# A change to a kernel

A Trainium2 kernel in raw Bass. Each change is traced through the code before it is run; then its result is given, and at the end why.

## The inputs

The reference program's inputs, by name, type and shape:

~~~text
x: float32 [12500, 256]
src: int32 [200000]
dst: int32 [200000]
edge_attr_96: float32 [200000, 96]
L0_gnn_u: float32 [8, 64]
L0_gnn_W1: float32 [608, 1024]
L0_gnn_b1: float32 [1024]
L0_gnn_W2: float32 [1024, 256]
L0_gnn_b2: float32 [256]
L1_gnn_W1: float32 [256, 256]
L1_gnn_att_src1: float32 [4, 64]
L1_gnn_att_dst1: float32 [4, 64]
L1_gnn_b1: float32 [256]
L1_gnn_W2: float32 [256, 256]
L1_gnn_att_src2: float32 [1, 256]
L1_gnn_att_dst2: float32 [1, 256]
L1_gnn_b2: float32 [256]
~~~

## The kernel

This version passes the check below. Parts that the changes do not touch are left out, as marked.

~~~python
import numpy as np
from contextlib import ExitStack, contextmanager
import concourse.bass as bass
from concourse import mybir
F32 = mybir.dt.float32
BF16 = mybir.dt.bfloat16
I32 = mybir.dt.int32
ALU = mybir.AluOpType
ACT = mybir.ActivationFunctionType
AX = mybir.AxisListType
P = 128
XF = 256
EF = 96
BIG = 1e30
# ... lines 15 to 21 stand in the diff
ROW = XF + 8
class Shapes:
    def __init__(self, nodes, edges):
        self.N, self.E = nodes, edges
        self.NT = -(-nodes // (14 * P)) * 14
        self.NP = self.NT * P
        self.ET = -(-edges // (32 * P)) * 32
        self.EP = self.ET * P
# ... lines 30 to 36 stand in the diff
        self.n, self.size = len(earlier), size
# ... lines 38 to 43 stand in the diff
    used = []
    def sem(name):
        used.append(nc.alloc_semaphore(f"{tag}_{name}"))
        return used[-1]
    with ExitStack() as c:
        yield c, sem
    nc.clear_and_free_semaphores(used)
    nc.all_engine_barrier()
class Chain:
    def __init__(self, eng, sem):
        self.eng, self.sem, self.n = eng, sem, 0
    def mark(self, ins):
        ins.then_inc(self.sem, 1)
        self.n += 1
        return self.n
    def wait(self):
        self.eng.wait_ge(self.sem, self.n)
    def __call__(self, ins):
        self.mark(ins)
        self.wait()
def attention(nc, s, layer, H, keep, dr, io):
    EA = s.EA
    W = XF + 2 * H
    V = XF + H
    D = XF // H
    HP = H * P
    groups = s.groups
    last = groups[-1]
    table, rows_out, first = dr[f"table{layer}"], dr[f"sums{layer}"], dr[f"first{layer}"]
# ... lines 73 to 79 stand in the diff
        GH = GROUP * H
        zf = sb("zf_", [P, GH + H])
        carried_w = sb("carried_w_", [P, H])
        ends = sb("ends_", [P, 2, 2 * H])
        totals = sb("totals_", [P, PARTS, PD * (1 + GROUP)])
        mask = sb("mask_", [P, 2, PD * (1 + GROUP)])
        diag = sb("diag_", [P, H, P])
        flows = sb("flows_", [P, H, P])
        flowsT = sb("flowsT_", [P, H, P])
        top = sb("top_", [P, H])
        new = sb("new_", [P, H])
        old = sb("old_", [P, H])
        fix = sb("fix_", [P, ROW])
        turned = [pb(f"turned{i}_", 3 * 512) for i in range(2)]
        pB, pT = pb("pB_"), pb("pT_")
        pO = turned[0][:, 0:512]
        leaky = pB[:, 0:GROUP * H].rearrange("p (k h) -> p k h", h=H)
# ... lines 97 to 103 stand in the diff
        gath_in = [sem(f"gath_in{i}") for i in range(SLOTS)]
        stored = [sem(f"stored{i}") for i in range(SLOTS)]
        own_in, first_in, nat_in = sem("own_in"), sem("first_in"), sem("nat_in")
        ready, ends_ready, ends_spread, prepared = sem("ready"), sem("ends_ready"), sem("ends_spread"), sem("prepared")
        vec, zf_ready, w_ready = sem("vec_"), sem("zf_ready"), sem("w_ready")
        masked, summed, rowed = sem("masked"), sem("summed"), sem("rowed")
        tops_ready, tops_spread, fix_in, exponents, flows_ready = (sem(n) for n in ("tops_ready", "tops_spread", "fix_in", "exponents", "flows_ready"))
        flows_turned, flows_copied, carried, vec_t, fixed = (sem(n) for n in ("flows_turned", "flows_copied", "carried", "vec_t", "fixed"))
        block = c.enter_context(nc.Block())
        runs = lambda view: view.rearrange("(p e) -> p e", p=P)
        laid = lambda flat, size: flat[:, 0:PD * (1 + size)].rearrange("p (d k) -> p d k", k=1 + size)
        outv = rows_out.rearrange("(p e) f -> p (e f)", p=P)
        @block.sync
        def _(sp):
            if layer == 1:
                sp.dma_start(nat, runs(io["dst"][0:s.EAP])).then_inc(nat_in, 16)
                sp.dma_start(nat_prev, runs(io["dst_prev"][0:s.EAP])).then_inc(nat_in, 16)
            sp.wait_ge(keep["first_out"], 16 * s.NT * layer)
            sp.dma_start(ad[:, :, :].rearrange("p e h -> p (e h)"),
                         first[0:s.EAP, :].rearrange("(p e) h -> p (e h)", p=P)).then_inc(first_in, 16)
# ... lines 124 to 130 stand in the diff
                                 in_offset=bass.IndirectOffsetOnAxis(ap=keep["dst0"][:, 0:1], axis=0)).then_inc(own_in, 16)
# ... lines 132 to 143 stand in the diff
                p.wait_ge(stored[i], 16 * len(groups[i::SLOTS]))
            p.indirect_dma_start(out=fix[:, :], out_offset=None, in_=rows_out,
                                 in_offset=bass.IndirectOffsetOnAxis(ap=keep["head"][:, 0:1], axis=0)).then_inc(fix_in, 16)
            p.wait_ge(fixed, 1)
            p.indirect_dma_start(out=rows_out, out_offset=bass.IndirectOffsetOnAxis(ap=keep["head"][:, 0:1], axis=0),
                                 in_=fix[:, :], in_offset=None).then_inc(keep["sums_out"], 16)
        @block.tensor
        def _(pe):
            if layer == 1:
                pe.wait_ge(ends_ready, 1)
                pe.matmul(pB[:, 0:P], keep["ones"][:, :], diag[:, 0, :], start=True, stop=True).then_inc(ends_spread, 1)
            pe.wait_ge(tops_ready, 1)
            pe.matmul(pB[:, 0:HP], keep["ones"][:, :], diag[:, :, :].rearrange("p h q -> p (h q)"),
                      start=True, stop=True).then_inc(tops_spread, 1)
            pe.wait_ge(flows_ready, 2)
            for h in range(H):
                mm = pe.transpose(pT[:, h * P:(h + 1) * P], flows[:, h, :], keep["ident"][:, :])
# ... lines 161 to 167 stand in the diff
                mm = pe.matmul(pO[:, XF + h:XF + h + 1], flowsT[:, h, :], run_ends[:, XF + h:XF + h + 1], start=True, stop=True,
                               skip_group_check=True)
            mm.then_inc(carried, 1)
        @block.scalar
        def _(a):
            def spread_mask(g):
                if g.n > 1:
                    a.wait_ge(summed, PARTS * (g.n - 1))
                held = keep["same"][:, g.first:g.end].unsqueeze(1).to_broadcast([P, PD, g.size])
                a.activation(laid(mask[:, g.n % 2, :], g.size)[:, :, 1:], held, ACT.Copy).then_inc(masked, 1)
            if layer == 1:
                a.wait_ge(prepared, 1)
            spread_mask(groups[0])
            for g in groups:
                a.wait_ge(zf_ready, g.n + 1)
                both = GH + H if g.n else GH
                a.activation(pT[:, 0:both], zf[:, 0:both], ACT.Exp).then_inc(w_ready, 1)
                if g is not last:
# ... lines 186 to 192 stand in the diff
            a.wait_ge(exponents, 2)
            a.activation(flows[:, :, :], flows[:, :, :], ACT.Exp).then_inc(flows_ready, 1)
            a.activation(old[:, :], old[:, :], ACT.Exp).then_inc(flows_ready, 1)
            a.wait_ge(flows_turned, 1)
            a.activation(flowsT[:, :, :].rearrange("p h q -> p (h q)"), pT[:, 0:HP], ACT.Copy).then_inc(flows_copied, 1)
        @block.vector
        def _(v):
            link = Chain(v, vec)
            def prepare():
                chain = Chain(v, ready)
                same, off = keep["same"], keep["off"]
                v.wait_ge(nat_in, 32)
                chain(v.tensor_tensor(same[:, :], nat, nat_prev, ALU.is_equal))
                chain(v.tensor_copy(small[:, 0:1], nat[:, EA - 1:EA]))
                chain(v.tensor_scalar(diag[:, 0, :], keep["ident"][:, :], small[:, 0:1], None, ALU.mult))
                v.sem_inc(ends_ready, 1)
                chain(v.tensor_tensor_scan(lead[:, 1:EA], same[:, 1:EA], same[:, 1:EA], 1.0, ALU.mult, ALU.min))
                chain(v.tensor_reduce(small[:, 1:2], lead[:, 1:EA], AX.X, ALU.add))
                chain(v.scalar_tensor_tensor(out=keep["head"][:, :], in0=keep["pidx"][:, :], scalar=float(EA), in1=small[:, 1:2],
                                             op0=ALU.mult, op1=ALU.add))
                chain(v.memset(same[:, 0:1], 0.0))
                chain(v.tensor_scalar(off[:, 0:EA], same[:, :], -1.0, BIG, ALU.add, ALU.mult))
                chain(v.memset(off[:, EA:EA + 1], -BIG))
                chain(v.tensor_scalar(lower, keep["iota"][:, :], keep["pidx"][:, :], None, ALU.is_lt))
                chain(v.tensor_copy(small[:, 2:3], nat[:, 0:1]))
                v.wait_ge(ends_spread, 1)
                chain(v.scalar_tensor_tensor(out=keep["flow"][:, :], in0=pB[:, 0:P], scalar=small[:, 2:3], in1=lower,
                                             op0=ALU.is_equal, op1=ALU.mult))
                chain(v.tensor_scalar(keep["flow"][:, :], keep["flow"][:, :], -1.0, BIG, ALU.add, ALU.mult))
                v.sem_inc(prepared, 1)
            def destination_scores():
                v.wait_ge(first_in, 16)
                v.wait_ge(own_in, 16)
                link(v.tensor_copy(ad[:, 0, :], own[:, V:W]))
                for h in range(H):
                    link(v.tensor_tensor_scan(ad[:, :, h], keep["same"][:, :], ad[:, :, h], 0.0, ALU.mult, ALU.add))
            def weights_before(g):
                return ends[:, (g.n - 1) % 2, 0:H]
            def maxima_before(g):
# ... lines 232 to 238 stand in the diff
                v.wait_ge(gath_in[g.slot], g.landed)
                link(v.tensor_tensor(z[:, 0:n, :], here[:, :, XF:V], ad[:, g.first:g.end, :], ALU.add))
                link(v.scalar_tensor_tensor(out=leaky[:, 0:n, :], in0=z[:, 0:n, :], scalar=0.2, in1=z[:, 0:n, :],
                                            op0=ALU.mult, op1=ALU.max))
                for h in range(H):
                    start = maxima_before(g)[:, h:h + 1] if g.n else -BIG
                    ins = v.tensor_tensor_scan(fw[:, h, 0:n], off[:, g.first:g.end], leaky[:, 0:n, h], start, ALU.add, ALU.max)
                link(ins)
                for h in range(H):
                    ins = v.tensor_tensor_scan(here[:, ::-1, V + h], off[:, g.first + 1:g.end + 1][:, ::-1],
                                               fw[:, h, 0:n][:, ::-1], -BIG, ALU.add, ALU.max)
                link(ins)
                ins = v.tensor_tensor(zm[:, 0:n, :], leaky[:, 0:n, :], here[:, :, V:W], ALU.subtract)
                if g.n:
                    ins = v.scalar_tensor_tensor(out=fa, in0=maxima_before(g), scalar=off[:, g.first:g.first + 1],
                                                 in1=here[:, 0, V:W], op0=ALU.add, op1=ALU.subtract)
                ins.then_inc(zf_ready, 1)
            def carry_weights(g):
                v.wait_ge(w_ready, g.n + 1)
# ... lines 258 to 264 stand in the diff
                    start = carried_w[:, h:h + 1] if g.n else 0.0
                    v.tensor_tensor_scan(here[:, :, XF + h], keep["same"][:, g.first:g.end], weights[:, 0:g.size, h],
                                         start, ALU.mult, ALU.add)
            def turn(g, q):
                h = q * H // PARTS
                into = laid(turned[q % 2], g.size)
                if g.n:
                    size = groups[g.n - 1].size
# ... lines 273 to 279 stand in the diff
                if not q:
                    v.wait_ge(masked, g.n + 1)
                if g.n and q % 2 == 0:
                    v.wait_ge(rowed, 2 * (g.n - 1) + q // 2 + 1)
                n = PD * (1 + g.size)
                v.tensor_tensor_scan(totals[:, q, 0:n], mask[:, g.n % 2, 0:n], turned[q % 2][:, 0:n], 0.0,
                                     ALU.mult, ALU.add).then_inc(summed, 1)
            def running_sums(g):
                carried_at = carry_weights(g)
                first = turn(g, 0)
                sum_weights(g, carried_at)
                second = turn(g, 1)
# ... lines 292 to 298 stand in the diff
                add_up(g, 2, third)
                add_up(g, 3, fourth)
            if layer == 1:
                prepare()
            for i in range(2):
                v.memset(laid(mask[:, i, :], GROUP)[:, :, 0], 0.0)
            destination_scores()
            for g in groups:
                maxima(g)
# ... lines 308 to 314 stand in the diff
                                 keep["flow"][:, :].unsqueeze(1).to_broadcast([P, H, P]), ALU.add))
            done(v.tensor_reduce(top[:, :], flows[:, :, :], AX.X, ALU.max))
            v.wait_ge(fix_in, 16)
            done(v.tensor_tensor(new[:, :], fix[:, V:W], top[:, :], ALU.max))
            v.tensor_tensor(flows[:, :, :], flows[:, :, :], new[:, :].unsqueeze(2).to_broadcast([P, H, P]),
                            ALU.subtract).then_inc(exponents, 1)
            v.tensor_tensor(old[:, :], fix[:, V:W], new[:, :], ALU.subtract).then_inc(exponents, 1)
            v.wait_ge(exponents, 2)
            done(v.tensor_copy(fix[:, V:W], new[:, :]))
            v.wait_ge(flows_ready, 2)
            done(v.tensor_tensor(fix[:, 0:XF].rearrange("p (h d) -> p h d", h=H), fix[:, 0:XF].rearrange("p (h d) -> p h d", h=H),
                                 old[:, :].unsqueeze(2).to_broadcast([P, H, D]), ALU.mult))
            done(v.tensor_tensor(fix[:, XF:V], fix[:, XF:V], old[:, :], ALU.mult))
            v.wait_ge(carried, 1)
            v.tensor_tensor(fix[:, 0:V], fix[:, 0:V], pO[:, 0:V], ALU.add).then_inc(fixed, 1)
            v.wait_ge(fixed, 1)
class At:
    def __init__(self, turn, k, per=2):
        self.turn, self.k, self.per = turn, k, per
        self.n = turn * per + k
        self.par = k % 2
        self.slot = k % per
        self.half = turn + k // per
    def plus(self, d):
        return At(self.turn, self.k + d, self.per)
def steps(eng, first, loop_first, loop_end, end, step, per=2):
    for n in range(first, loop_first):
        step(At(0, n, per), n)
    turns = max(0, (loop_end - loop_first) // per)
    if turns:
        with eng.Fori(0, turns) as turn:
            for k in range(per):
                step(At(turn, loop_first + k, per), None)
    for n in range(loop_first + per * turns, end):
        step(At(0, n, per), n)
def edge_chains(nc, s, io, dr, keep):
    NT, NP, ET = s.NT, s.NP, s.ET
    JB = 14
    NBL = NT // JB
    COUNTS = 3
    EW = s.EP // P
    G = next(g for g in range(16, 0, -1) if EW % g == 0)
    GB = G // 2
    BW = EW // 2
    BLOCKS = s.EP // 2
    NS = s.NT // 2
    HID = io["w1"].shape[1]
    HC = HID // P
    GF = io["u"].shape[1]
    N2 = 2 * P
    XB = 3
    NG = EW // G
    BUFS = 3
    with stage(nc, "edge_chains") as (c, sem):
        sb = lambda n, sh, dt=F32: c.enter_context(nc.sbuf_tensor(n, sh, dt))
        last_all = sb("last_all", [P, ET])
        ea = sb("ea", [P, BUFS, G, EF])
        duo = sb("duo", [P, 2, 2, GB, EF])
        run = sb("run", [P, BUFS, GB, 2, EF])
        begin = sb("begin_e", [P, 2, EF])
        last_run = sb("last_run", [P, 2, EF])
        nat = sb("nat", [P, EW], I32)
        nat_prev = sb("nat_prev", [P, EW], I32)
        same = sb("same_e", [P, EW])
        joins = sb("joins", [P, BW])
        parts_off = sb("parts_off", [P, BW])
        cut = sb("cut_e", [P, 2])
        count_i = sb("count_i", [P, EW], I32)
        place = last_all[:, 0:EW]
        first_i = sb("first_i", [P, 1], I32)
        dummy_i = sb("dummy_i", [P, 1], I32)
        head = sb("head", [P, 1])
        none = sb("none_e", [P, 1])
        head_i = sb("head_i", [P, 1], I32)
        first_f = sb("first_f", [P, NT])
        half_i = sb("half_i", [P, 2, NT], I32)
        half = sb("half", [P, 2, NT])
        filled = sb("filled_e", [P, NT])
        at_row = sb("at_row", [P, NT])
        whole = sb("whole", [P, 2])
# ... lines 395 to 424 left out
        rows = sb("dst_rows", [P, 2, JB, P], I32)
# ... lines 426 to 451 left out
        stored = [sem(f"run_stored{i}") for i in range(BUFS)]
# ... lines 453 to 466 left out
        runv = dr["rows"][0:BLOCKS, :].rearrange("(p b) f -> p b f", p=P)
# ... lines 468 to 479 left out
        assert HEADS_AT < NG and PAIR == 2 and EW <= ET and G % 2 == 0
        @block.sync
        def _(sp):
# ... lines 483 to 497 left out
            for q in range(2):
                sp.dma_start(dr["rows"][BLOCKS + q * P:BLOCKS + (q + 1) * P, :],
                             begin[:, :, :].rearrange("p m f -> p (m f)")).then_inc(blank_out, 16)
            for g in range(NG):
                if g == NG - 1:
                    sp.wait_ge(chained, 2 * GB * g + GB)
                    sp.dma_start(runv[:, g * GB:g * GB + GB // 2, :], run[:, g % BUFS, 0:GB // 2, :, :]
                                 .rearrange("p b m f -> p b (m f)")).then_inc(stored[g % BUFS], 16)
                    sp.wait_ge(chained, 2 * GB * (g + 1))
                    sp.dma_start(runv[:, g * GB + GB // 2:(g + 1) * GB, :], run[:, g % BUFS, GB // 2:GB, :, :]
                                 .rearrange("p b m f -> p b (m f)")).then_inc(stored[g % BUFS], 16)
# ... lines 509 to 513 left out
                sp.dma_start(runv[:, g * GB:(g + 1) * GB, :],
                             run[:, g % BUFS, :, :, :].rearrange("p b m f -> p b (m f)")).then_inc(stored[g % BUFS], 16)
# ... lines 516 to 522 left out
            for i in range(BUFS):
                sp.wait_ge(stored[i], 16 * len(range(i, NG, BUFS)) + 16 * (i == LAST))
# ... lines 525 to 598 left out
        def _(g):
# ... lines 600 to 611 left out
            for b in range(NBL):
# ... lines 613 to 615 left out
                for q in range(JB):
                    g.indirect_dma_start(
                        out=rows[:, b % 2, q, :], out_offset=None, in_=tiles_of("dst"),
# ... lines 619 to 623 left out
            for i in range(BUFS):
                g.wait_ge(stored[i], 16 * len(range(i, NG, BUFS)) + 16 * (i == LAST))
            g.indirect_dma_start(out=fix[:, :, :].rearrange("p m f -> p (m f)"), out_offset=None, in_=dr["rows"],
                                 in_offset=bass.IndirectOffsetOnAxis(ap=head_i[:, 0:1], axis=0)).then_inc(fix_in, 16)
            g.wait_ge(fixed, 2)
            g.indirect_dma_start(out=dr["rows"], out_offset=bass.IndirectOffsetOnAxis(ap=head_i[:, 0:1], axis=0),
# ... lines 630 to 690 left out
        def _(v):
# ... lines 692 to 718 left out
            def whole_tiles(b):
                js = slice(b * JB, (b + 1) * JB)
                v.wait_ge(counted_act, JB * (b + 1))
                v.tensor_scalar(full_i[:, js], signs[:, js], 0.5, ET / 2, ALU.mult, ALU.add).then_inc(full_ready, 1)
            def edges_of_tile(b):
                js = slice(b * JB, (b + 1) * JB)
                v.wait_ge(rows_in[b % 2], 16 * JB * (b // 2 + 1))
                v.tensor_tensor(le[:, :, :], rows[:, b % 2, :, :], node[:, js].unsqueeze(2).to_broadcast([P, JB, P]),
# ... lines 727 to 730 left out
            def ends():
# ... lines 732 to 749 left out
            def blocks_of_nodes():
# ... lines 751 to 765 left out
                done(v.tensor_tensor(keep["first"][:, :], at_row[:, :], beyond[:, :], ALU.add))
# ... lines 767 to 771 left out
                done(v.tensor_tensor(lone[:, 0:2, :], lone[:, 0:2, :], filled[:, :].unsqueeze(1).to_broadcast([P, 2, NT]),
                                     ALU.mult))
                done(v.tensor_scalar(lone[:, 2:4, :], lone[:, 0:2, :], -1.0, BIG, ALU.add, ALU.mult))
            def heads_of_runs():
                link = Chain(v, headed)
                v.wait_ge(counted, 3)
                link(v.scalar_tensor_tensor(out=place[:, 1:EW], in0=same[:, 1:EW], scalar=float(EW), in1=count_i[:, 1:EW],
                                            op0=ALU.mult, op1=ALU.add))
                link(v.memset(place[:, 0:1], float(EW)))
                link(v.tensor_reduce(head[:, :], place[:, :], AX.X, ALU.min))
                link(v.tensor_scalar(whole[:, 0:1], head[:, :], float(EW), None, ALU.is_ge))
                link(v.tensor_scalar(head_i[:, :], head[:, :], float(EW), None, ALU.min))
                link(v.tensor_scalar(head_i[:, :], head_i[:, :], 1, None, ALU.arith_shift_right))
                link(v.tensor_copy(head[:, :], head_i[:, :]))
                link(v.scalar_tensor_tensor(out=none[:, :], in0=head[:, :], scalar=0.0, in1=dummy_i[:, :],
                                            op0=ALU.is_equal, op1=ALU.mult))
                link(v.tensor_tensor(head[:, :], head[:, :], first_i[:, :], ALU.add))
                link(v.tensor_tensor(head[:, :], head[:, :], none[:, :], ALU.max))
                link(v.tensor_copy(head_i[:, :], head[:, :]))
                v.sem_inc(heads, 1)
                link(v.tensor_tensor(whole[:, 0:1], whole[:, 0:1], same[:, 0:1], ALU.mult))
                link(v.tensor_scalar(whole[:, 1:2], whole[:, 0:1], -1.0, BIG, ALU.add, ALU.mult))
                for m in range(2):
                    link(v.tensor_copy(wide[:, m, :], whole[:, m:m + 1].to_broadcast([P, EF])))
                v.sem_inc(heads, 1)
            def between(g):
# ... lines 798 to 801 left out
                if g == END_AT:
                    ends()
# ... lines 804 to 821 left out
            for e in range(BW):
# ... lines 823 to 830 left out
                if k == 0:
                    v.wait_ge(paired, 2 * (g + 1))
                    if g >= BUFS:
                        v.wait_ge(stored[g % BUFS], 16 * (g // BUFS))
# ... lines 835 to 875 left out
def node_mlp(nc, s, io, dr, keep):
# ... lines 877 to 879 left out
    H = 4
# ... lines 881 to 883 left out
    R = 3 * EF - 2 * P
    EA = s.EA
    BACK = 6
    with stage(nc, "node_mlp") as (c, sem):
        sb = lambda n, sh, dt=F32: c.enter_context(nc.sbuf_tensor(n, sh, dt))
# ... lines 889 to 923 left out
        zeros = sb("zeros", [P, EA])
# ... lines 925 to 958 left out
        def all_steps(eng, step, first=-1):
            steps(eng, first, LOOP, LOOP_END, NS + 1, step)
        @block.sync
        def _(sp):
# ... lines 963 to 966 left out
            def step(at, n):
                if n is None or n + 2 < NS:
                    if n is None or n >= 0:
                        sp.wait_ge(res_ready, at.n + 1)
                    nxt = at.plus(2)
                    if n is None or n + 2 >= 1:
                        sp.dma_start(x[:, nxt.par, :, :], tile2(xv, nxt.n)).then_inc(x_in[nxt.par], 16)
                        if n is None or n + 2 >= 2:
# ... lines 975 to 977 left out
                if n is None or n >= 1:
# ... lines 979 to 984 left out
            sp.dma_start(b2[:, :], io["b2"].unsqueeze(0).to_broadcast([P, XF])).then_inc(b2_in, 16)
# ... lines 986 to 991 left out
            for h in range(H):
                sp.dma_start(first1[:, h * EA:(h + 1) * EA], zeros[:, :]).then_inc(zeros_out, 16)
# ... lines 994 to 1003 left out
        def _(g):
            def lone_edges(n):
                for t in range(2):
                    for i in range(2):
                        g.indirect_dma_start(
                            out=lone_ea[:, n % 2, t, i, :], out_offset=None, in_=io["ea"],
                            in_offset=bass.IndirectOffsetOnAxis(ap=keep["gather"][:, 1 + i, 2 * n + t:2 * n + t + 1], axis=0),
                        ).then_inc(agg_in[n % 2], 16)
            def last_pairs(n):
                for t in range(2):
                    g.indirect_dma_start(
                        out=agg[:, n % 2, t, :], out_offset=None, in_=dr["rows"],
                        in_offset=bass.IndirectOffsetOnAxis(ap=keep["gather"][:, 0, 2 * n + t:2 * n + t + 1], axis=0),
                    ).then_inc(agg_in[n % 2], 16)
            def scores_to_edges(n):
                for j in range(2 * n, 2 * n + 2):
                    g.wait_ge(ald_ready, j + 1)
                    g.indirect_dma_start(
                        out=dr["first1"], out_offset=bass.IndirectOffsetOnAxis(ap=keep["first"][:, j:j + 1], axis=0),
# ... lines 1023 to 1039 left out
        def _(pe):
            pe.wait_ge(w1_in, 16 * 5)
            def products(at, kk):
                for h in range(2):
                    cols = slice((2 * kk + h) * P, (2 * kk + h + 1) * P)
# ... lines 1045 to 1048 left out
            def step(at, n):
                nxt, prev = at.plus(1), at.plus(-1)
                mlp = n is None or 0 <= n < NS
                if mlp:
                    pe.wait_ge(t_copied, at.n + 2)
                    pe.wait_ge(m1_added, at.n * KK + 2)
                    for h in range(2):
                        for kk in range(KK):
                            rows = slice(kk * R, (kk + 1) * R)
                            pe.matmul(pM1[kk][:, h * N2:(h + 1) * N2], w1r[rows, h, :], fT[rows, at.par, 2, :],
# ... lines 1059 to 1061 left out
                if n is None or n >= 1:
# ... lines 1063 to 1071 left out
                if n is None or n + 1 < NS:
# ... lines 1073 to 1079 left out
                if n is None or n >= 1:
                    pe.wait_ge(gt_copied, prev.n + 2)
                if n is None or n + 1 < NS:
# ... lines 1083 to 1085 left out
                for t in range(2):
                    if n == 1 and t == 0:
                        pe.wait_ge(projected, 1)
                    if n is None or n >= 1:
# ... lines 1090 to 1106 left out
        def _(a):
# ... lines 1108 to 1119 left out
            def step(at, n):
                nxt, prev = at.plus(1), at.plus(-1)
                mlp = n is None or 0 <= n < NS
                if n is None or n >= 1:
                    roots(prev, 1)
                if n is None or n + 1 < NS:
                    roots(nxt, 0)
                if n is None or n >= 1:
# ... lines 1128 to 1131 left out
                if n is None or n + 1 < NS:
                    normal(nxt, 0, x[:, nxt.par, :, :], hrow[:, nxt.par, :, :], h_ready)
            a.dma_start(wg[:, :, 0:XF], io["g1_w"].rearrange("(k p) n -> p k n", p=P)).then_inc(wg_in, 16)
            for m, name in enumerate(("g1_src", "g1_dst")):
                a.dma_start(att[:, m, :], io[name].rearrange("h d -> (h d)").unsqueeze(0)
                            .to_broadcast([P, XF])).then_inc(wg_in, 16)
            a.dma_start(g2b[:, :], io["g2_b"].unsqueeze(0).to_broadcast([P, XF])).then_inc(g2b_in, 16)
            a.dma_start(g1b[:, 0:XF], io["g1_b"].unsqueeze(0).to_broadcast([P, XF])).then_inc(g1b_in, 16)
            a.dma_start(wg2[:, :, 0:XF], io["g2_w"].rearrange("(k p) n -> p k n", p=P)).then_inc(late_in, 16)
            for m, name in enumerate(("g2_src", "g2_dst")):
                a.dma_start(att2[:, m, :], io[name].rearrange("h d -> (h d)").unsqueeze(0)
                            .to_broadcast([P, XF])).then_inc(late_in, 16)
            all_steps(a, step)
        @block.vector
        def _(v):
# ... lines 1147 to 1152 left out
            def statistics(at, w, src):
# ... lines 1154 to 1161 left out
                v.tensor_scalar(var[:, w, :].unsqueeze(2), mv[:, w, :, 1:2], LN_EPS, None, ALU.add).then_inc(var_ready[w], 1)
            def inverse(at, w):
# ... lines 1164 to 1166 left out
                v.scalar_tensor_tensor(out=nb[:, w, :].unsqueeze(2), in0=mv[:, w, :, 0:1], scalar=-1.0,
                                       in1=rstd[:, w, :].unsqueeze(2), op0=ALU.mult, op1=ALU.mult).then_inc(nb_ready[w], 1)
# ... lines 1169 to 1174 left out
            def biased(at, n):
                if n == 0:
                    v.wait_ge(g2b_in, 16)
                if n is None or n >= 2:
                    v.wait_ge(x1_out[at.par], at.half * 16)
                v.tensor_tensor(x1b[:, at.par, :, :], x1[:, at.par, :, :],
                                g2b[:, :].unsqueeze(1).to_broadcast([P, 2, XF]), ALU.add).then_inc(x1b_ready, 1)
            def joined_edges(at, n):
                v.wait_ge(agg_in[at.par], at.half * 96 + 96)
                if n is None or n >= 1:
# ... lines 1185 to 1198 left out
            def features(at):
                v.wait_ge(mids, at.n * 8 + 8)
                for t in range(2):
# ... lines 1202 to 1207 left out
                    ins = v.tensor_scalar(feat[:, at.par, t, 2 * P:3 * P].rearrange("p (g r) -> p g r", g=4),
                                          whole[:, 0, EF - R:EF].unsqueeze(1).to_broadcast([P, 4, R]),
                                          inv[:, bass.ds(j, 1)], None, ALU.mult)
                ins.then_inc(feat_ready, 1)
# ... lines 1212 to 1217 left out
            def residual(at):
# ... lines 1219 to 1221 left out
                v.tensor_tensor(res[:, at.par, :, :], res[:, at.par, :, :],
                                b2[:, :].unsqueeze(1).to_broadcast([P, 2, XF]), ALU.add).then_inc(res_ready, 1)
            def step(at, n):
                nxt, prev = at.plus(1), at.plus(-1)
                back = n is None or n >= 1
                front = n is None or n + 1 < NS
                mlp = n is None or 0 <= n < NS
                if back:
                    result(prev, None if n is None else n - 1)
# ... lines 1231 to 1235 left out
                if front:
                    inverse(nxt, 0)
                    if n is not None and n <= 1:
# ... lines 1239 to 1254 left out
                if back:
                    for t in range(2):
                        v.wait_ge(go_ready, prev.n * 2 + (t + 1))
                        if t == 0 and (n is None or n >= 3):
# ... lines 1259 to 1263 left out
                        if n is not None and t == 0 and prev.n == 0:
# ... lines 1265 to 1267 left out
                        if t == 0 and (n is None or n + 2 < NS):
                            joined_edges(at.plus(2), None if n is None else n + 2)
                if back:
                    biased(prev, None if n is None else n - 1)
# ... lines 1272 to 1293 left out
class Shares:
    def __init__(self, nc, c, sem, s, layer, H, keep, dr):
        self.s, self.H, self.keep = s, H, keep
        self.W = XF + 2 * H
        self.CH = 2 * PER
        self.rows = dr[f"sums{layer}"]
        sb = lambda n, sh: c.enter_context(nc.sbuf_tensor(f"{n}_c{layer}", sh, F32))
        self.acc = sb("acc", [P, 2, self.CH, ROW])
# ... lines 1302 to 1306 left out
    def gather(self, g, n):
        for u in range(2):
            j = 2 * n + u
            g.indirect_dma_start(
                out=self.acc[:, n // PER % 2, j % self.CH, :], out_offset=None, in_=self.rows,
# ... lines 1312 to 1314 left out
        s, H, keep = self.s, self.H, self.keep
# ... lines 1316 to 1319 left out
    def maxima(self, v, chain, ch):
        H, js = self.H, slice(ch * self.CH, (ch + 1) * self.CH)
        ga, gb = self.shares[:, 0, js, :], self.shares[:, 1, js, :]
        v.wait_ge(self.acc_in[ch % 2], 16 * self.CH * (ch // 2 + 1))
        chain(v.tensor_tensor(ga, self.acc[:, ch % 2, :, XF + H:self.W],
                              self.none[:, js].unsqueeze(2).to_broadcast([P, self.CH, H]), ALU.add))
# ... lines 1326 to 1332 left out
    def divide(self, v, chain, ch):
        H, js = self.H, slice(ch * self.CH, (ch + 1) * self.CH)
# ... lines 1335 to 1340 left out
        chain(v.tensor_tensor(both, both, den.rearrange("p j h -> p (j h)").unsqueeze(1).to_broadcast([P, 2, self.CH * H]), ALU.mult))
def close_first(nc, s, H, io, dr, keep):
# ... lines 1343 to 1346 left out
    BUFS = 4
    AHEAD = 10
    LATE = 3
    with stage(nc, "close_first") as (c, sem):
        sb = lambda n, sh, dt=F32: c.enter_context(nc.sbuf_tensor(f"{n}_c1", sh, dt))
# ... lines 1352 to 1360 left out
        grow = sb("grow", [P, BUFS, 2, ROW])
# ... lines 1362 to 1390 left out
        def _(g):
# ... lines 1392 to 1394 left out
            for n in range(NS + LATE):
# ... lines 1396 to 1398 left out
                if n >= LATE:
                    g.wait_ge(ald_ready, n - LATE + 1)
                    for j in (2 * (n - LATE), 2 * (n - LATE) + 1):
                        g.indirect_dma_start(
                            out=dr["first2"], out_offset=bass.IndirectOffsetOnAxis(ap=keep["first"][:, j:j + 1], axis=0),
# ... lines 1404 to 1452 left out
        def _(v):
            chain = Chain(v, vec)
            v.memset(grow[:, :, :, WG:ROW], 0.0).then_inc(filled, 1)
            sh.own_scores(v, chain)
            sh.maxima(v, chain, 0)
            for n in range(NS + 1):
                if n < NS:
# ... lines 1460 to 1463 left out
                    v.tensor_tensor(t1[:, n % 2, :, :].rearrange("p t (h d) -> p t h d", h=H),
                                    sh.acc[:, n // PER % 2, 2 * n % sh.CH:2 * n % sh.CH + 2, 0:XF].rearrange("p t (h d) -> p t h d", h=H),
                                    two(sh.shares[:, 0], n).unsqueeze(3).to_broadcast([P, 2, H, D]), ALU.mult).then_inc(summed, 1)
                    v.wait_ge(own_in[n % AHEAD], 16 * (n // AHEAD + 1))
                    v.tensor_tensor(own[:, n % 2, :, :].rearrange("p t (h d) -> p (t h) d", h=H),
                                    hrow[:, n % AHEAD, :, :].rearrange("p t (h d) -> p (t h) d", h=H),
                                    two(sh.shares[:, 1], n).rearrange("p t h -> p (t h)").unsqueeze(2)
                                    .to_broadcast([P, 2 * H, D]), ALU.mult).then_inc(own_ready, 1)
# ... lines 1472 to 1484 left out
def close_last(nc, s, H, io, dr, keep):
    NT, NS = s.NT, s.NT // 2
    BUFS = 6
    with stage(nc, "close_last") as (c, sem):
        sb = lambda n, sh, dt=F32: c.enter_context(nc.sbuf_tensor(f"{n}_c2", sh, dt))
# ... lines 1490 to 1565 left out
def gnn_layer_then_gat(nc, s, io):
    H1, H2 = io["g1_src"].shape[0], io["g2_src"].shape[0]
    dram = lambda n, sh, dt=F32: nc.dram_tensor(n, sh, dt).ap()
    dr = dict(rows=dram("rows_d", [s.EP // 2 + 2 * P, 2 * EF]), pre=dram("pre_d", [s.NT // 2, P, io["w1"].shape[1] // P, 2 * P]),
              x1=dram("x1_d", [s.NP, XF]), wg2=dram("wg2_d", [P, 2, XF + 2]))
    for layer, H in ((1, H1), (2, H2)):
        dr[f"table{layer}"] = dram(f"table{layer}_d", [s.NP, ROW])
        dr[f"sums{layer}"] = dram(f"sums{layer}_d", [s.EAP, ROW])
        dr[f"first{layer}"] = dram(f"first{layer}_d", [s.EAP + s.NP, H])
    with ExitStack() as c:
        sb = lambda n, sh, dt=F32: c.enter_context(nc.sbuf_tensor(n, sh, dt))
        keep = dict(ident=sb("k_ident", [P, P]), iota=sb("k_iota", [P, P], BF16), ones=sb("k_ones", [P, P]),
                    cnt=sb("k_cnt", [P, s.NT]), pidx=sb("k_pidx", [P, 1]),
                    als=sb("k_als", [P, s.NT, H1]), ald=sb("k_ald", [P, s.NT, H1]),
                    gather=sb("k_gather", [P, 3, s.NT], I32), first=sb("k_first", [P, s.NT], I32),
                    src=sb("k_src", [P, s.EA], I32), dst0=sb("k_dst0", [P, 1], I32), head=sb("k_head", [P, 1], I32),
                    same=sb("k_same", [P, s.EA]), off=sb("k_off", [P, s.EA + 1]), flow=sb("k_flow", [P, P]))
# ... lines 1583 to 1619 left out
~~~

## The check

Each version is built for the chip and then run in the instruction-level simulator with its race detector on. The run must end, and the outputs must be finite and agree with the reference within bounds. A version can fail by a data race, a semaphore race, a deadlock, NaN or inf, wrong values, a read of memory that it has not written, or a refusal by the build. The simulator fills memory that was never written with NaN and refuses most reads of bytes that still belong to an earlier tile.

## Change 1, to the kernel above

~~~diff
--- before.py
+++ after.py
@@ -15,7 +15,7 @@
 LN_EPS = 1e-5
 PAD_NODE = 1 << 20
 GROUP = 23
-TAPER = (12, 6, 5)
+TAPER = (18, 16, 12)
 SLOTS = 3
 PARTS = 4
 PD = XF // PARTS
@@ -30,7 +30,7 @@
         self.EA = -(-edges // (GROUP * P)) * GROUP
         self.EAP = self.EA * P
         self.groups = []
-        for size in [GROUP] * (self.EA // GROUP - 1) + list(TAPER):
+        for size in [GROUP] * ((self.EA - sum(TAPER)) // GROUP) + list(TAPER):
             self.groups.append(Group(self.groups, size))
 class Group:
     def __init__(self, earlier, size):
@@ -38,6 +38,12 @@
         self.first = sum(g.size for g in earlier)
         self.end = self.first + size
         self.slot, self.use = self.n % SLOTS, self.n // SLOTS
+        self.row = self.first % (SLOTS * GROUP)
+        self.rows = slice(self.row, self.row + size)
+        self.last_row = self.row + size - 1
+        assert self.row + size <= SLOTS * GROUP
+        over = range(self.row // GROUP, self.last_row // GROUP + 1)
+        self.overwrites = [max((g.n for g in earlier if g.size == GROUP and g.slot == i), default=None) for i in over]
         self.landed = 16 * (size + sum(g.size for g in earlier if g.slot == self.slot))
 @contextmanager
 def stage(nc, tag):
@@ -73,7 +79,7 @@
     with stage(nc, f"attention{layer}") as (c, sem):
         sb = lambda n, sh, dt=F32: c.enter_context(nc.sbuf_tensor(f"{n}{layer}", sh, dt))
         pb = lambda n, size=512: c.enter_context(nc.psum_tensor(f"{n}{layer}", [P, size], F32))
-        rows = sb("rows_", [P, SLOTS, GROUP, ROW])
+        rows = sb("rows_", [P, SLOTS * GROUP, ROW])
         ad = sb("ad_", [P, EA, H])
         own = sb("own_", [P, ROW])
         z = sb("z_", [P, GROUP, H])
@@ -97,7 +103,7 @@
         fw = pB[:, P:P + H * GROUP].rearrange("p (h k) -> p h k", h=H)
         zm, fa = zf[:, 0:GH].rearrange("p (k h) -> p k h", h=H), zf[:, GH:GH + H]
         weights, fade = pT[:, 0:GH].rearrange("p (k h) -> p k h", h=H), pT[:, GH:GH + H]
-        spare = rows[:, SLOTS - 1, :, :].rearrange("p k w -> p (k w)")
+        spare = rows[:, (SLOTS - 1) * GROUP:, :].rearrange("p k w -> p (k w)")
         nat, nat_prev = spare[:, 0:EA].bitcast(I32), spare[:, EA:2 * EA].bitcast(I32)
         lead, small = spare[:, 2 * EA:3 * EA], spare[:, 3 * EA:3 * EA + 4]
         lower = flows[:, 0, :]
@@ -124,7 +130,7 @@
             for g in groups:
                 sp.wait_ge(rowed, 2 * g.n + 2)
                 sp.dma_start(outv[:, g.first * ROW:g.end * ROW],
-                             rows[:, g.slot, 0:g.size, :].rearrange("p k w -> p (k w)")).then_inc(stored[g.slot], 16)
+                             rows[:, g.rows, :].rearrange("p k w -> p (k w)")).then_inc(stored[g.slot], 16)
         @block.gpsimd
         def _(p):
             p.indirect_dma_start(out=own[:, :], out_offset=None, in_=table,
@@ -132,12 +138,13 @@
             for g in groups:
                 if layer == 1 and g.n == SLOTS - 1:
                     p.wait_ge(prepared, 1)
-                if g.use:
-                    p.wait_ge(stored[g.slot], 16 * g.use)
+                for old in g.overwrites:
+                    if old is not None:
+                        p.wait_ge(stored[groups[old].slot], 16 * (groups[old].use + 1))
                 for k in range(g.size):
                     e = g.first + k
                     p.indirect_dma_start(
-                        out=rows[:, g.slot, k, :], out_offset=None, in_=table,
+                        out=rows[:, g.row + k, :], out_offset=None, in_=table,
                         in_offset=bass.IndirectOffsetOnAxis(ap=keep["src"][:, e:e + 1], axis=0),
                     ).then_inc(gath_in[g.slot], 16)
             for i in range(SLOTS):
@@ -161,7 +168,7 @@
             mm.then_inc(flows_turned, 1)
             pe.wait_ge(flows_copied, 1)
             pe.wait_ge(rowed, 2 * len(groups))
-            run_ends = rows[:, last.slot, last.size - 1, :]
+            run_ends = rows[:, last.last_row, :]
             for h in range(H):
                 pe.matmul(pO[:, h * D:(h + 1) * D], flowsT[:, h, :], run_ends[:, h * D:(h + 1) * D], start=True, stop=True,
                           skip_group_check=True)
@@ -186,7 +193,7 @@
                     spread_mask(groups[g.n + 1])
                 for q in range(PARTS):
                     a.wait_ge(summed, PARTS * g.n + q + 1)
-                    ins = a.activation(rows[:, g.slot, 0:g.size, q * PD:(q + 1) * PD],
+                    ins = a.activation(rows[:, g.rows, q * PD:(q + 1) * PD],
                                        laid(totals[:, q, :], g.size)[:, :, 1:].rearrange("p d k -> p k d"), ACT.Copy)
                     if q % 2:
                         ins.then_inc(rowed, 1)
@@ -232,7 +239,7 @@
                 return ends[:, (g.n - 1) % 2, H:2 * H]
             def maxima(g):
                 n = g.size
-                here, off = rows[:, g.slot, 0:n, :], keep["off"]
+                here, off = rows[:, g.rows, :], keep["off"]
                 if n < GROUP:
                     v.wait_ge(summed, PARTS * (g.n - 1))
                     v.memset(laid(mask[:, g.n % 2, :], n)[:, :, 0], 0.0)
@@ -258,7 +265,7 @@
                 if g.n:
                     return link.mark(v.tensor_tensor(carried_w[:, :], weights_before(g), fade, ALU.mult))
             def sum_weights(g, at):
-                here = rows[:, g.slot, 0:g.size, :]
+                here = rows[:, g.rows, :]
                 if g.n:
                     v.wait_ge(vec, at)
                 for h in range(H):
@@ -273,7 +280,7 @@
                     v.tensor_scalar(into[:, :, 0], laid(totals[:, q, :], size)[:, :, size], fade[:, h:h + 1], None, ALU.mult)
                 else:
                     v.memset(into[:, :, 0], 0.0)
-                return link.mark(v.tensor_tensor(into[:, :, 1:].rearrange("p d k -> p k d"), rows[:, g.slot, 0:g.size, q * PD:(q + 1) * PD],
+                return link.mark(v.tensor_tensor(into[:, :, 1:].rearrange("p d k -> p k d"), rows[:, g.rows, q * PD:(q + 1) * PD],
                                                  weights[:, 0:g.size, h:h + 1].to_broadcast([P, g.size, PD]), ALU.mult))
             def add_up(g, q, at):
                 v.wait_ge(vec, at)
@@ -292,7 +299,7 @@
                 add_up(g, 0, first)
                 add_up(g, 1, second)
                 v.wait_ge(summed, PARTS * g.n + 1)
-                link.mark(v.tensor_copy(ends[:, g.n % 2, :], rows[:, g.slot, g.size - 1, XF:W]))
+                link.mark(v.tensor_copy(ends[:, g.n % 2, :], rows[:, g.last_row, XF:W]))
                 third = turn(g, 2)
                 v.wait_ge(summed, PARTS * g.n + 2)
                 fourth = turn(g, 3)
@@ -308,7 +315,7 @@
                 if g is last:
                     done = Chain(v, vec_t)
                     v.tensor_tensor(diag[:, :, :], keep["ident"][:, :].unsqueeze(1).to_broadcast([P, H, P]),
-                                    rows[:, g.slot, g.size - 1, V:W].unsqueeze(2).to_broadcast([P, H, P]), ALU.mult).then_inc(tops_ready, 1)
+                                    rows[:, g.last_row, V:W].unsqueeze(2).to_broadcast([P, H, P]), ALU.mult).then_inc(tops_ready, 1)
                 running_sums(g)
             v.wait_ge(tops_spread, 1)
             done(v.tensor_tensor(flows[:, :, :], pB[:, 0:HP].rearrange("p (h q) -> p h q", h=H),
~~~

### Trace

1. The diff, hunk by hunk.
 - `TAPER` goes from (12, 6, 5) to (18, 16, 12).
 - The count of full groups becomes `(self.EA - sum(TAPER)) // GROUP`.
 - `Group` gains `row`, `rows`, `last_row`, an assertion and `overwrites`. `slot`, `use` and `landed` stay.
 - `rows` in SBUF becomes [P, 69, ROW] instead of [P, 3, 23, ROW].
 - `spare` becomes rows 46 to 68.
 - The store on sync reads `rows[:, g.rows, :]` and still increments `stored[g.slot]`.
 - The gather on gpsimd waits over `g.overwrites` instead of on `stored[g.slot]`, writes row `g.row + k`, and still increments `gath_in[g.slot]`.
 - `run_ends`, the ScalarE write-back, `maxima`, `sum_weights`, `turn`, the `ends` copy and the `diag` product are re-indexed.

2. Group sizes. `EA` is a multiple of 23 and the taper sums to 46, so there are m = EA/23 - 2 full groups, then 18, 16 and 12. The sum is 23m + 46 = EA, so every edge column is covered. For EA = 1564 as an example, m = 66 and the groups are numbered 0 to 68. The largest group is still 23, so `zf`, `fw`, `totals` and `mask` hold every size.

3. Rows. A full group n has `first` = 23n and `row` = 23(n % 3), which equals the old slot base. With m % 3 = 0 the tapers take rows 0–17, 18–33 and 34–45. With m % 3 = 1 they take 23–40, 41–56 and 57–68, ending exactly at 69. With m % 3 = 2 the second taper starts at 64 and 64 + 16 = 80, so `assert self.row + size <= SLOTS * GROUP` would stop the build. That branch is left open here; the remaining steps take the two residues that build.

4. Does each gather wait for the store of the bytes it overwrites? For a full group n, `over` holds only block n % 3, and the latest full group with that slot is n - 3. The wait is 16·((n-3)//3 + 1) = 16·use, as before. With m = 66, taper 66 covers block 0 and waits for group 63. Taper 67 covers rows 18–33, blocks 0 and 1, and waits for 63 and 64: 16·22 on `stored[0]` and 16·22 on `stored[1]`. Taper 68 covers rows 34–45, block 1, and waits for 64. The tapers do not overlap one another. The data in `rows` is therefore safe.

5. Can a `stored` wait be met by a different store? The next store on `stored[0]` after group 63 is that of 66, and it comes after the gather of 66, which itself waits for 63. The next on `stored[1]` after 64 is 67, likewise behind its own gather. Group 65 on `stored[2]` has only the closing total wait behind it. These waits have one set of increments each.

6. The same question for `gath_in`. The vector waits `v.wait_ge(gath_in[g.slot], g.landed)`, with `landed` a running total over groups of equal slot. Such a total identifies one group only if no later group on that slot has gathers in flight before the wait passes. The removed lines `if g.use:` / `p.wait_ge(stored[g.slot], 16 * g.use)` gave that: group n could not issue until group n - 3 was stored, and that store follows `rowed`, ScalarE, `summed` and hence the vector's wait for group n - 3.

7. Group 68 with m = 66: slot 68 % 3 = 2, and the previous group on slot 2 is 65. `overwrites` for 68 names only 64. Neither 66 nor 67 waits for 65 (step 4), so gpsimd can issue the 12 gathers of 68 once 63 and 64 are stored.

8. Does the store of 64 imply that the vector has passed its wait for 65? The loop is `for g in groups:`, `maxima(g)`, then `running_sums(g)`. The vector finishes `running_sums(64)` with `add_up(g, 3, fourth)`; that raises `summed`, ScalarE raises `rowed`, and sync stores 64. `maxima(65)`, holding the wait on `gath_in[2]`, comes after `running_sums(64)` and is no ancestor of that store. So nothing orders it before gpsimd's issue of 68.

9. The numbers: `landed` for 65 is 16·23·22 = 8096, and group 68 adds up to 16·12 = 192. If a gather of 65 still lacks some increments, those of 68 can fill the count to 8096. Does the shared queue order them? The Trainium skill's DMA page says it does not: a DMA's up to 16 engines finish independently, and two DMAs in flight that share one semaphore can pass a wait before the earlier one has fully landed. It asks for one semaphore per in-flight slot. The `gath_in` index still follows `slot`, while the reuse wait now follows rows. The wait for 65 can be met by different increments.

10. The other residue. With m = 49, taper 51 has slot 0, the slot of group 48, but rows 57–68 lie in block 2 and its wait names group 47. The miss is the same. In general the third taper lies in block (m + 1) % 3 and waits for m - 2, while its slot predecessor is m - 1. The second taper names both m - 3 and m - 2, and m - 2 is its predecessor, so it is covered.

11. The remaining hunks.
 - `spare` is the third block, whose first gather is group 2, guarded by `p.wait_ge(prepared, 1)`; its size is 23·264 = 6072 words as before.
 - The mask memset in `maxima` runs for all three tapers, sizes 18, 16 and 12 all being below 23, and waits for `summed` of the group two earlier.
 - `turn` takes the previous group's `size` for the end column of `totals`, which fits 23→18→16→12.
 - `run_ends`, `ends` and `diag` read `last_row`, written by the gather or ScalarE under the same row index.
 - Slices of a 69-row tensor stay single-step on dim 0, so the operands remain legal.

12. Weighing. Row contents, store waits and mask logic close. The third taper's gathers join `gath_in` beside those of the last full group with no ordering against the vector's wait, for every residue that builds. The assertion would fail first only if m % 3 = 2, which step 3 leaves open. The forecast is a semaphore race on `gath_in`, with a build refusal as the lesser possibility.

Verdict before the run: it fails with a semaphore race (chance of passing: 17 in 100).

### Result

The version failed with a semaphore race.

~~~text
SemaphoreRace: Pool (I-19320) increments semaphore 105:attention1_gath_in2 from 8096 to 8112 and is not ordered after DVE (I-23251)'s wait for it >= 8096, which can be met by Pool (I-19145) (incremented it to 7744), Pool (I-19148) (incremented it to 7760), Pool (I-19151) (incremented it to 7776), Pool (I-19154) (incremented it to 7792), Pool (I-19157) (incremented it to 7808), Pool (I-19160) (incremented it to 7824), Pool (I-19163) (incremented it to 7840), Pool (I-19166) (incremented it to 7856), Pool (I-19169) (incremented it to 7872), Pool (I-19172) (incremented it to 7888), Pool (I-19175) (incremented it to 7904), Pool (I-19178) (incremented it to 7920), Pool (I-19181) (incremented it to 7936), Pool (I-19184) (incremented it to 7952), Pool (I-19187) (incremented it to 7968), Pool (I-19190) (incremented it to 7984), Pool (I-19193) (incremented it to 8000), Pool (I-19196) (incremented 
~~~

## Trying a fix

Steps 7 to 9 found it. In the message, Pool I-19320 is the first of group 68's 12 gathers, raising `attention1_gath_in2` from 8096 to 8112; DVE I-23251 is `maxima(65)`'s wait for 8096. The list of Pool increments it counts is cut off.

~~~diff
--- before.py
+++ after.py
@@ -139,4 +139,6 @@
                 if layer == 1 and g.n == SLOTS - 1:
                     p.wait_ge(prepared, 1)
+                if g.use:
+                    p.wait_ge(zf_ready, g.n - SLOTS + 1)
                 for old in g.overwrites:
                     if old is not None:
~~~

`maxima(65)` raises `zf_ready` to 66 after its `gath_in[2]` wait, so group 68's gathers now follow that wait without waiting for group 65's store. Later `zf_ready` increments follow the counted ones through `w_ready`. Group 65's gathers are issued earlier, so no cycle arises, and no semaphore or byte is added. The store waits already close. The remaining risk is an unseen fault in left-out lines or in the new taper sizes. Chance of passing: 88 in 100.

The patched version passed the check.

The run confirms that the added `zf_ready` wait removes the race and that no further fault shows in the simulator; the patched version was not run on a chip. It cures the fault. Only group 68 gains order, behind `maxima(65)`; for every earlier group the stores in `overwrites` already imply the wait. What it gives up is issuing those 12 gathers before that point. Rows, taper and store waits stay as changed.

## Why change 1 failed

The deciding rule is the check's own: where the increments are all equal, as the gathers' 16 are here, an increment that a wait did not count must be ordered after that wait or after the increments it counted. Before the change, `p.wait_ge(stored[g.slot], 16 * g.use)` supplied this, because the slot's previous store follows the vector's wait. A chip could read stale rows of group 65; not run.

The trace in hindsight. The forecast was right, and steps 7 to 9 decided it. Step 6 is stricter than the rule with its "only if": gathers of a later group that are ordered after the increments the wait counts would be safe too, even before the wait passes. The forecast does not turn on this, since group 68's gathers are ordered after neither. One statement is false in step 11: `run_ends`, `ends` and `diag` read `last_row`, "written by the gather or ScalarE". Columns `XF:V` and `V:W` are last written there by the vector's `tensor_tensor_scan` lines in `sum_weights` and `maxima`. The doubt over the edge count is settled: the count in the message fits 66 full groups, so `EA` is 1564 and the assertion holds.

To carry over. When a change moves or removes a buffer-reuse wait, check whether a running-total semaphore relied on the old wait to keep later increments behind the consumer's wait or behind the increments which that wait counts.
